# A change to a kernel

A Trainium2 kernel in Tile for eight cores. Each change is traced through the code before it is run; then its result is given, and at the end why.

## The inputs

From the reference program:

~~~python
kernel_name = 'mk_flamingo_gated_d1_seqx_r8_c3ecbb'
~~~

The reference program's inputs, by name, type and shape, before any split over the cores:

~~~text
x: bfloat16 [16, 256, 128]
ctx_512: bfloat16 [16, 64, 64]
g_xattn: bfloat16 [1]
g_ffn: bfloat16 [1]
L0_xattn_Wk: bfloat16 [128, 128]
L0_xattn_bk: bfloat16 [128]
L0_xattn_Wq: bfloat16 [128, 128]
L0_xattn_bq: bfloat16 [128]
L0_xattn_Wv: bfloat16 [128, 128]
L0_xattn_bv: bfloat16 [128]
L0_xattn_Wck: bfloat16 [64, 128]
L0_xattn_bck: bfloat16 [128]
L0_xattn_Wcq: bfloat16 [128, 128]
L0_xattn_bcq: bfloat16 [128]
L0_xattn_Wcv: bfloat16 [64, 128]
L0_xattn_bcv: bfloat16 [128]
L0_xattn_Wp: bfloat16 [128, 128]
L0_xattn_bp: bfloat16 [128]
L0_ffn_gate_w: bfloat16 [16, 128]
L0_ffn_w1: bfloat16 [16, 64, 128]
L0_ffn_w3: bfloat16 [16, 64, 128]
L0_ffn_w2: bfloat16 [16, 128, 64]
L0_ffn_sw1: bfloat16 [64, 128]
L0_ffn_sw3: bfloat16 [64, 128]
L0_ffn_sw2: bfloat16 [128, 64]
~~~

## The kernel

This version passes the check below.

~~~python
from contextlib import ExitStack
from concourse import mybir
from concourse.libnrt import CoreAddress
from concourse.replica_groups import get_dma_mask_from_physical, logical_to_physical_core_id
BF = mybir.dt.bfloat16
F32 = mybir.dt.float32
AF = mybir.ActivationFunctionType
OP = mybir.AluOpType
AX = mybir.AxisListType
ET = mybir.EngineType
SCALE = float(1.0 / 8.0 ** 0.5)
UNITS = [(0, 0), (0, 1), (1, 1), (1, 0)]
def input_shard_spec():
    eight = ("core_a", "core_b", "hbm")
    return {"x": (eight, None, None), "ctx_512": (eight, None, None)}
def kernel(tc, ins, outs):
    nc = tc.nc
    out = outs[0]
    X = {k.replace("L0_xattn_", "").replace("L0_ffn_", ""): v for k, v in ins.items()}
    with ExitStack() as es:
        es.enter_context(tc.manual_schedule())
        cst = es.enter_context(tc.sbuf_pool(name="cst", bufs=1))
        wrk = es.enter_context(tc.sbuf_pool(name="wrk", bufs=2))
        pS = es.enter_context(tc.psum_pool(name="pS", bufs=2))
        pB = es.enter_context(tc.psum_pool(name="pB", bufs=1))
        def ct(shape, dt, name):
            return cst.tile(shape, dt, name=name, tag=name)
        def spair(dt=F32, n=512):
            return pS.tile([128, 2, n], dt, name="S", tag="S")
        def bank(dt=F32, n=512):
            return pB.tile([128, n], dt, name="bk", tag="bk", bufs=2)
        xp = ct([128, 2, 2, 128], BF, "xp")
        xv = X["x"][:, :, :].rearrange("b (w p) c -> p b w c", w=2)
        W = {n: ct([64 if n in ("Wck", "Wcv") else 128, 128], BF, "t" + n)
             for n in ("Wq", "Wk", "Wv", "Wcq", "Wck", "Wcv", "Wp")}
        ctxn = ct([128, 64], BF, "ctxn")
        bcol = ct([128, 4], BF, "bcol")
        gcol = ct([128, 2], BF, "gcol")
        brow2 = ct([1, 2, 128], BF, "brow2")
        bprow = ct([1, 128], BF, "bprow")
        gn = ct([16, 128], BF, "gn")
        w1n = ct([128, 9, 128], BF, "w1n")
        w3n = ct([128, 9, 128], BF, "w3n")
        w2n = ct([128, 17, 64], BF, "w2n")
        def ldw(q, n):
            q.dma_start(out=W[n][:], in_=X[n][:, :])
        nc.sync.dma_start(out=xp[:, 0], in_=xv[:, 0])
        ldw(nc.scalar, "Wk")
        nc.sync.dma_start(out=ctxn[:], in_=X["ctx_512"][:, :, :].flatten_outer_dims())
        nc.scalar.preload_act_table_set("natural_log_exp_and_others")
        ldw(nc.sync, "Wck")
        ldw(nc.sync, "Wq")
        nc.sync.dma_start(out=brow2[:, 0, :], in_=X["bq"][:].unsqueeze(0))
        ldw(nc.sync, "Wcq")
        nc.sync.dma_start(out=brow2[:, 1, :], in_=X["bcq"][:].unsqueeze(0))
        nc.sync.dma_start(out=xp[:, 1], in_=xv[:, 1])
        ldw(nc.sync, "Wv")
        ldw(nc.sync, "Wcv")
        ldw(nc.sync, "Wp")
        nc.sync.dma_start(out=gcol[:, 0:1], in_=X["g_xattn"][:].unsqueeze(0).broadcast_to([128, 1]))
        nc.sync.dma_start(out=gcol[:, 1:2], in_=X["g_ffn"][:].unsqueeze(0).broadcast_to([128, 1]))
        for i, n in ((2, "bv"), (3, "bcv")):
            nc.sync.dma_start(out=bcol[:, i:i + 1], in_=X[n][:].unsqueeze(1))
        nc.sync.dma_start(out=bprow[:], in_=X["bp"][:].unsqueeze(0))
        nc.sync.dma_start(out=w3n[:, 0:8, :], in_=X["w3"][:, :, :].rearrange("e (q g) d -> (e q) g d", g=8))
        nc.sync.dma_start(out=w3n[0:64, 8, :], in_=X["sw3"][:, :])
        nc.sync.dma_start(out=gn[:], in_=X["gate_w"][:, :])
        nc.sync.dma_start(out=w1n[:, 0:8, :], in_=X["w1"][:, :, :].rearrange("e (q g) d -> (e q) g d", g=8))
        nc.sync.dma_start(out=w1n[0:64, 8, :], in_=X["sw1"][:, :])
        nc.sync.dma_start(out=w2n[:, 0:16, :], in_=X["w2"][:, :, :].rearrange("e d h -> d e h"))
        nc.sync.dma_start(out=w2n[:, 16, :], in_=X["sw2"][:, :])
        ident = ct([128, 128], BF, "ident")
        epst = ct([128, 2], F32, "epst")
        QQ = ct([128, 2, 4, 2, 256], BF, "QQ")
        VB = ct([128, 2, 4, 8, 18], BF, "VB")
        VC = ct([128, 2, 8, 18], BF, "VC")
        tri = ct([128, 64], BF, "tri")
        ones1 = ct([1, 256], BF, "ones1")
        NP = 4
        P = [ct([128, 2, 512], BF, f"P{k}") for k in range(NP)]
        PC = [ct([128, 2, 512], BF, f"PC{k}") for k in range(2)]
        hm = ct([128, 4], F32, "hm")
        w2T = ct([128, 9, 128], BF, "w2T")
        nc.gpsimd.memset(ident[:], 1.0)
        nc.gpsimd.affine_select(out=ident[:], in_=ident[:], pattern=[[1, 128]], compare_op=OP.is_equal,
                                fill=0.0, base=0, channel_multiplier=-1)
        nc.vector.memset(epst[:, 0:1], 1e-5)
        nc.vector.memset(epst[:, 1:2], -0.5)
        nc.vector.memset(ones1[:], 1.0)
        nc.vector.memset(QQ[:, 0], 0.0)
        nc.vector.memset(QQ[:, 1], 0.0)
        nc.gpsimd.memset(VB[:], 0.0)
        nc.gpsimd.memset(VC[:], 0.0)
        for h in range(2):
            sl = slice(64 * h, 64 * h + 64)
            nc.gpsimd.memset(VB[sl, :, :, :, 9 * h + 8:9 * h + 9], 1.0)
            nc.gpsimd.memset(VC[sl, :, :, 9 * h + 8:9 * h + 9], 1.0)
        nc.gpsimd.memset(tri[:], 1.0)
        for h in range(2):
            nc.gpsimd.affine_select(out=tri[64 * h:64 * h + 64, :], in_=tri[64 * h:64 * h + 64, :], pattern=[[1, 64]],
                                    compare_op=OP.is_ge, fill=0.0, base=0, channel_multiplier=-1)
        for k in range(NP):
            nc.gpsimd.memset(P[k][:, :, 0:64], 0.0)
        nc.gpsimd.memset(w1n[64:128, 8, :], 0.0)
        nc.gpsimd.memset(w3n[64:128, 8, :], 0.0)
        nc.gpsimd.memset(w2T[64:128, 8, :], 0.0)
        def stats(mv, w, src, tag):
            st = wrk.tile([128, 6], F32, name="st" + tag, tag="st")
            nc.vector.bn_stats(out=st[:], in_=src)
            nc.vector.bn_aggr(out=mv[:, w, :], in_=st[:])
        def rstd_pool(rs, var):
            nc.vector.tensor_scalar(out=rs, in0=var, scalar1=1e-5, scalar2=None, op0=OP.add)
            nc.gpsimd.tensor_tensor(out=rs, in0=rs, in1=epst[:, 1:2].broadcast_to(list(rs.shape)), op=OP.pow)
        def norm(dst, src, mean, rs):
            nc.vector.tensor_scalar(out=dst, in0=src, scalar1=mean, scalar2=rs, op0=OP.subtract, op1=OP.mult)
        xn = ct([128, 2, 2, 128], BF, "xn")
        xnT = ct([128, 2, 256], BF, "xnT")
        ctxT = ct([64, 128], BF, "ctxT")
        kT = ct([128, 2, 256], BF, "kT")
        qT = ct([128, 512], BF, "qT")
        KP = [ct([128, 2, 4, 2, 64], BF, f"KP{s}") for s in range(2)]
        KC = [ct([128, 2, 2, 64], BF, f"KC{s}") for s in range(2)]
        mvA = ct([128, 2, 2, 2], F32, "mvA")
        rsA = ct([128, 2, 2], F32, "rsA")
        def ln1_stats(b):
            for w in range(2):
                stats(mvA[:, b], w, xp[:, b, w, :], "a")
        def ln1_norm(b):
            for w in range(2):
                norm(xn[:, b, w, :], xp[:, b, w, :], mvA[:, b, w, 0:1], rsA[:, b, w:w + 1])
        def ln1_T(b):
            t = bank(BF, 1024)
            for w in range(2):
                nc.tensor.transpose(t[:, w * 128:w * 128 + 128], xn[:, b, w, :], ident[:])
            nc.vector.tensor_copy(xnT[:, b, :], t[:, 0:256])
        def kmask(b, s, eng):
            for h in range(2):
                eng.tensor_scalar(out=KP[s][:, b, :, h, :], in0=kT[:, b, :].rearrange("c (m k) -> c m k", k=64),
                                  scalar1=hm[:, 2 * s + h:2 * s + h + 1], scalar2=None, op0=OP.mult)
        def vproj(b):
            t = bank()
            for a in range(2):
                nc.tensor.matmul(t[:, a * 128:a * 128 + 128], lhsT=xnT[:, b, a * 128:a * 128 + 128], rhs=W["Wv"][:],
                                 start=True, stop=True)
            for h in range(2):
                for o in range(2):
                    src = t[64 * o:64 * o + 64, 0:256].rearrange("k (a p e d) -> k a p e d", a=2, e=2, d=8)[:, :, :, h, :]
                    dst = VB[64 * h:64 * h + 64, b].rearrange("k (a o) p e -> k a o p e", o=2)[:, :, o, :, 9 * h:9 * h + 8]
                    nc.vector.tensor_copy(dst, src)
        def vcproj():
            t = bank()
            nc.tensor.matmul(t[:, 0:128], lhsT=ctxT[:], rhs=W["Wcv"][:], start=True, stop=True)
            for h in range(2):
                for b in range(2):
                    src = t[64 * b:64 * b + 64, 0:128].rearrange("k (p e d) -> k p e d", e=2, d=8)[:, :, h, :]
                    nc.vector.tensor_copy(VC[64 * h:64 * h + 64, b, :, 9 * h:9 * h + 8], src)
        def qproj(b):
            t = bank()
            for j, n in enumerate(("Wq", "Wcq")):
                o = t[:, 256 * j:256 * j + 256]
                nc.tensor.matmul(o, lhsT=W[n][:], rhs=xnT[:, b, :], start=True, stop=False)
                nc.tensor.matmul(o, lhsT=brow2[:, j, :], rhs=ones1[:], start=False, stop=True)
            return t
        def qgroup(b, i):
            r = slice(32 * i, 32 * i + 32)
            return r, QQ[r, b, i].rearrange("p j q -> p (j q)")
        nctr = [0]
        class Item:
            pass
        def mk_item(u, kind, prs):
            it = Item()
            it.u, it.kind, it.prs = u, kind, prs
            return it
        def scores(it):
            b, qt = UNITS[it.u]
            q0 = 128 * qt
            S = it.S = spair()
            if it.kind == "C":
                it.P = PC[b]
                for pr in range(8):
                    i, s = pr // 2, pr % 2
                    nc.tensor.matmul(S[:, pr // 4, (pr % 4) * 128:(pr % 4) * 128 + 128],
                                     lhsT=KC[s][:, b].rearrange("c h k -> c (h k)"),
                                     rhs=QQ[:, b, i, 1, q0:q0 + 128], start=True, stop=True)
                nc.scalar.activation(out=it.P[:], in_=S[:], func=AF.Exp, scale=SCALE)
                return
            it.P = P[nctr[0] % NP]
            nctr[0] += 1
            if it.kind == "B":
                blocks = [(0, 64, 1, 64), (64, 128, 0, 0)]
                n = 320
            else:
                blocks = [(0, 64, 3, 192), (64, 128, 2, 128), (192, 128, 1, 128), (320, 128, 0, 128)]
                n = 448
            for x, pr in enumerate(it.prs):
                i, s = pr // 2, pr % 2
                for (c0, w, m, qa) in blocks:
                    nc.tensor.matmul(S[:, x, c0:c0 + w], lhsT=KP[s][:, b, m].rearrange("c h k -> c (h k)"),
                                     rhs=QQ[:, b, i, 0, qa:qa + w], start=True, stop=True)
                if it.kind == "B":
                    nc.tensor.matmul(S[:, x, 192:320], lhsT=KC[s][:, b].rearrange("c h k -> c (h k)"),
                                     rhs=QQ[:, b, i, 1, q0:q0 + 128], start=True, stop=True)
            nc.scalar.activation(out=it.P[:, :, 64:64 + n], in_=S[:, :, 0:n], func=AF.Exp, scale=SCALE)
        def mask(it, eng):
            if it.kind == "C":
                return
            mv_ = it.P[:, :, 64:192].rearrange("p i (a q) -> p i a q", q=64)
            eng.tensor_tensor(out=mv_, in0=mv_, in1=tri[:].unsqueeze(1).unsqueeze(1).broadcast_to([128, 2, 2, 64]),
                              op=OP.mult)
        Yt = {}
        def pv(it):
            b, qt = UNITS[it.u]
            if it.u not in Yt:
                Yt[it.u] = pB.tile([128, 2, 8, 18], F32, name="Y", tag="Y", bufs=1)
            Y = Yt[it.u]
            Pk = it.P
            if it.kind == "C":
                for pr in range(8):
                    nc.tensor.matmul(Y[:, 1, pr, :], lhsT=Pk[:, pr // 4, (pr % 4) * 128:(pr % 4) * 128 + 128],
                                     rhs=VC[:, b, pr, :], start=True, stop=True)
                return
            ms = [1, 0] if it.kind == "B" else [3, 2, 1, 0]
            for x, pr in enumerate(it.prs):
                for j, m in enumerate(ms):
                    nc.tensor.matmul(Y[:, 0, pr, :], lhsT=Pk[:, x, 128 * j:128 * j + 128], rhs=VB[:, b, m, pr, :],
                                     start=j == 0, stop=j == len(ms) - 1)
                if it.kind == "B":
                    nc.tensor.matmul(Y[:, 1, pr, :], lhsT=Pk[:, x, 256:384], rhs=VC[:, b, pr, :], start=True, stop=True)
        tg = ct([128, 2], F32, "tg")
        Wps = ct([128, 128], BF, "Wps")
        brow = ct([1, 128], BF, "brow")
        bvc = ct([128, 1], BF, "bvc")
        w1T = ct([128, 9, 128], BF, "w1T")
        w3T = ct([128, 9, 128], BF, "w3T")
        gT = ct([128, 16], BF, "gT")
        def gates():
            nc.scalar.activation(out=tg[:], in_=gcol[:], func=AF.Exp, scale=2.0)
            nc.vector.tensor_scalar(out=tg[:], in0=tg[:], scalar1=1.0, scalar2=None, op0=OP.add)
            nc.vector.reciprocal(tg[:], tg[:])
            nc.vector.tensor_scalar(out=tg[:], in0=tg[:], scalar1=-2.0, scalar2=1.0, op0=OP.mult, op1=OP.add)
            nc.vector.tensor_scalar(out=Wps[:], in0=W["Wp"][:], scalar1=tg[:, 0:1], scalar2=None, op0=OP.mult)
            nc.vector.tensor_tensor(out=bvc[:], in0=bcol[:, 2:3], in1=bcol[:, 3:4], op=OP.add)
        def bias_row():
            t = bank()
            nc.tensor.matmul(t[0:1, 0:128], lhsT=bvc[:], rhs=Wps[:], start=True, stop=True)
            nc.vector.scalar_tensor_tensor(out=brow[:], in0=bprow[:], scalar=tg[0:1, 0:1], in1=t[0:1, 0:128],
                                           op0=OP.mult, op1=OP.add)
        def wT(src, dst, g0, n):
            t = bank(BF, 1024)
            for g in range(n):
                nc.tensor.transpose(t[:, g * 128:g * 128 + 128], src[:, g0 + g, :], ident[:])
            nc.vector.tensor_copy(dst[:, g0:g0 + n, :].rearrange("p g c -> p (g c)"), t[:, 0:n * 128])
        def gTprep():
            t = bank(BF, 1024)
            nc.tensor.transpose(t[:, 0:16], gn[:], ident[0:16, 0:16])
            nc.vector.tensor_copy(gT[:], t[:, 0:16])
        def w2prep(part):
            t = bank(BF, 1024)
            if part < 2:
                w2v = w2n[:, 0:16, :].rearrange("d e (q g) -> d g e q", g=8)
                for g in range(4):
                    nc.tensor.transpose(t[:, g * 128:g * 128 + 128], w2v[:, 4 * part + g, :, :], ident[:])
                nc.vector.tensor_scalar(out=w2T[:, 4 * part:4 * part + 4, :].rearrange("p g c -> p (g c)"),
                                        in0=t[:, 0:512], scalar1=tg[:, 1:2], scalar2=None, op0=OP.mult)
            else:
                nc.tensor.transpose(t[0:64, 0:128], w2n[:, 16, :], ident[:])
                nc.vector.tensor_scalar(out=w2T[0:64, 8, :], in0=t[0:64, 0:128], scalar1=tg[0:64, 1:2], scalar2=None,
                                        op0=OP.mult)
        x1 = pB.tile([128, 4, 128], F32, name="x1", tag="x1", bufs=1)
        res = ct([128, 4, 128], BF, "res")
        def chain(u, last):
            b, qt = UNITS[u]
            Y = Yt[u]
            rc = wrk.tile([128, 2, 16], F32, name="rc", tag="rc")
            yn = wrk.tile([128, 2, 128], BF, name="yn", tag="yn")
            yv = Y[:].rearrange("p s a (e d) -> p s (a e) d", d=9)
            nc.vector.reciprocal(rc[:], yv[:, :, :, 8])
            nc.vector.tensor_tensor(out=yn[:].rearrange("p s (h d) -> p s h d", d=8), in0=yv[:, :, :, 0:8],
                                    in1=rc[:].unsqueeze(3).broadcast_to([128, 2, 16, 8]), op=OP.mult)
            xo = x1[:, u, :]
            nc.tensor.matmul(xo, lhsT=ident[:], rhs=xp[:, b, qt, :], start=u == 0, stop=False, skip_group_check=True)
            nc.tensor.matmul(xo, lhsT=ones1[:, 0:128], rhs=brow[:], start=False, stop=False, skip_group_check=True)
            yield
            t = bank()
            for s in range(2):
                nc.tensor.matmul(t[:, 0:128], lhsT=yn[:, s, :], rhs=ident[:], start=s == 0, stop=s == 1)
            yT = wrk.tile([128, 128], BF, name="yT", tag="yT")
            nc.vector.tensor_copy(yT[:], t[:, 0:128])
            yield
            nc.tensor.matmul(xo, lhsT=yT[:], rhs=Wps[:], start=False, stop=False, skip_group_check=True)
            mv = wrk.tile([128, 1, 2], F32, name="mv", tag="mv")
            rs = wrk.tile([128, 1], F32, name="rs", tag="rs")
            stats(mv, 0, xo, "b")
            rstd_pool(rs[:], mv[:, 0, 1:2])
            x2 = wrk.tile([128, 128], BF, name="x2", tag="x2")
            norm(x2[:], xo, mv[:, 0, 0:1], rs[:])
            yield
            t = bank(BF, 1024)
            nc.tensor.transpose(t[:, 0:128], x2[:], ident[:])
            x2T = ct([128, 128], BF, f"x2T{u}")
            nc.vector.tensor_copy(x2T[:], t[:, 0:128])
            yield
            lg = bank()
            nc.tensor.matmul(lg[:, 0:16], lhsT=x2T[:], rhs=gT[:], start=True, stop=True)
            m8 = wrk.tile([128, 8], F32, name="m8", tag="m8")
            sh = wrk.tile([128, 16], F32, name="sh", tag="sh")
            ex = wrk.tile([128, 16], F32, name="ex", tag="ex")
            th = wrk.tile([128, 16], F32, name="th", tag="th")
            sm = wrk.tile([128, 1], F32, name="sm", tag="sm")
            nc.vector.max(out=m8[:], in_=lg[:, 0:16])
            nc.vector.tensor_scalar(out=sh[:], in0=lg[:, 0:16], scalar1=m8[:, 0:1], scalar2=None, op0=OP.subtract)
            if u < 2:
                nc.scalar.activation(out=ex[:], in_=sh[:], func=AF.Exp)
            else:
                den = wrk.tile([128, 16], F32, name="den", tag="den")
                nc.scalar.activation(out=ex[:], in_=sh[:], func=AF.Tanh, scale=0.5)
                nc.vector.tensor_scalar(out=den[:], in0=ex[:], scalar1=-1.0, scalar2=1.0, op0=OP.mult, op1=OP.add)
                nc.vector.reciprocal(den[:], den[:])
                nc.vector.scalar_tensor_tensor(out=ex[:], in0=ex[:], scalar=1.0, in1=den[:], op0=OP.add, op1=OP.mult)
            yield
            nc.vector.scalar_tensor_tensor(out=th[:], in0=lg[:, 0:16], scalar=m8[:, 3:4], in1=ex[:], op0=OP.is_ge,
                                           op1=OP.mult, accum_out=sm[:])
            nc.vector.reciprocal(sm[:], sm[:])
            cmb = wrk.tile([128, 16, 8], BF, name="cmb", tag="cmb")
            nc.vector.tensor_scalar(out=cmb[:], in0=th[:].unsqueeze(2).broadcast_to([128, 16, 8]), scalar1=sm[:],
                                    scalar2=None, op0=OP.mult)
            yield
            t = bank()
            nc.tensor.matmul(t[:, 0:128], lhsT=cmb[:].rearrange("p e r -> p (e r)"), rhs=ident[:], start=True, stop=True)
            cB = ct([128, 128], BF, f"cB{u}")
            nc.vector.tensor_copy(cB[:], t[:, 0:128])
            yield
            h3 = [bank(), bank()]
            uu = ct([128, 9, 128], BF, f"uu{u}")
            for k in range(2):
                for g in range(4):
                    nc.tensor.matmul(h3[k][:, g * 128:g * 128 + 128], lhsT=w3T[:, 4 * k + g, :], rhs=x2T[:],
                                     start=True, stop=True)
                nc.vector.tensor_tensor(out=uu[:, 4 * k:4 * k + 4, :], in0=h3[k][:].rearrange("p (g t) -> p g t", g=4),
                                        in1=cB[:].unsqueeze(1).broadcast_to([128, 4, 128]), op=OP.mult)
                if not last:
                    yield
            t = bank()
            nc.tensor.matmul(t[:, 0:128], lhsT=w3T[:, 8, :], rhs=x2T[:], start=True, stop=True)
            nc.vector.tensor_copy(uu[:, 8, :], t[:, 0:128])
            done[u] = (x2T, uu)
            yield
        done = {}
        sil = {}
        def moe_h1(u):
            x2T, uu = done[u]
            S = spair()
            for g in range(8):
                nc.tensor.matmul(S[:, g // 4, (g % 4) * 128:(g % 4) * 128 + 128], lhsT=w1T[:, g, :], rhs=x2T[:],
                                 start=True, stop=True)
            t = bank()
            nc.tensor.matmul(t[:, 0:128], lhsT=w1T[:, 8, :], rhs=x2T[:], start=True, stop=True)
            sl = wrk.tile([128, 9, 128], BF, name="sil", tag="sil")
            nc.scalar.activation(out=sl[:, 0:8, :].rearrange("p (b g) c -> p b (g c)", b=2), in_=S[:], func=AF.Silu)
            nc.scalar.activation(out=sl[:, 8, :], in_=t[:, 0:128], func=AF.Silu)
            sil[u] = sl
        def moe_out(u, eng):
            x2T, uu = done[u]
            act = wrk.tile([128, 9, 128], BF, name="act", tag="act")
            for g0, n in ((0, 4), (4, 5)):
                eng.tensor_tensor(out=act[:, g0:g0 + n, :], in0=uu[:, g0:g0 + n, :], in1=sil[u][:, g0:g0 + n, :],
                                  op=OP.mult)
                for g in range(g0, g0 + n):
                    nc.tensor.matmul(x1[:, u, :], lhsT=act[:, g, :], rhs=w2T[:, g, :], start=False, stop=g == 8,
                                     skip_group_check=True)
            nc.vector.tensor_copy(res[:, u, :], x1[:, u, :])
        ev0 = ct([128, 8, 3, 128], BF, "ev0")
        ev1 = ct([128, 8, 128], BF, "ev1")
        items = []
        for u, (b, qt) in enumerate(UNITS):
            if qt == 0:
                items += [mk_item(u, "B", (2 * k, 2 * k + 1)) for k in range(4)]
            else:
                items += [mk_item(u, "C", ())] + [mk_item(u, "A", (2 * k, 2 * k + 1)) for k in range(4)]
        t = bank(BF, 1024)
        nc.tensor.transpose(t[0:64, 0:128], ctxn[:], ident[:])
        ln1_stats(0)
        nc.scalar.activation(out=rsA[:, 0], in_=mvA[:, 0, :, 1], func=AF.Ln, bias=epst[:, 0:1])
        nc.scalar.activation(out=rsA[:, 0], in_=rsA[:, 0], func=AF.Exp, scale=-0.5)
        nc.vector.tensor_copy(ctxT[:], t[0:64, 0:128])
        nc.vector.reduce_sum(
            out=hm[:], in_=ident[:].rearrange("p (i j d) -> p j i d", j=4, d=8), axis=AX.XY)
        ln1_norm(0)
        tkc = bank()
        nc.tensor.matmul(tkc[:, 0:128], lhsT=W["Wck"][:], rhs=ctxT[:], start=True, stop=True)
        for s in range(2):
            for h in range(2):
                nc.scalar.activation(out=KC[s][:, :, h, :], in_=tkc[:, 0:128].rearrange("c (b k) -> c b k", k=64),
                                     func=AF.Copy, scale=hm[:, 2 * s + h:2 * s + h + 1])
        ln1_T(0)
        t = bank()
        nc.tensor.matmul(t[:, 0:256], lhsT=W["Wk"][:], rhs=xnT[:, 0, :], start=True, stop=True)
        tq = qproj(0)
        nc.vector.tensor_copy(kT[:, 0, :], t[:, 0:256])
        for i in range(2):
            r, dst = qgroup(0, i)
            nc.scalar.copy(dst, tq[r, :])
        kmask(0, 0, nc.vector)
        kmask(0, 1, nc.vector)
        for i in range(2, 4):
            r, dst = qgroup(0, i)
            nc.vector.tensor_copy(dst, tq[r, :])
        def kproj1():
            t = bank()
            nc.tensor.matmul(t[:, 0:256], lhsT=W["Wk"][:], rhs=xnT[:, 1, :], start=True, stop=True)
            nc.vector.tensor_copy(kT[:, 1, :], t[:, 0:256])
            kmask(1, 0, nc.vector)
            kmask(1, 1, nc.vector)
        def qproj1():
            t = qproj(1)
            nc.vector.tensor_copy(qT[:], t[:])
            for i in range(4):
                r, dst = qgroup(1, i)
                nc.vector.tensor_copy(dst, qT[r, :])
        fill = {
            1: [lambda: vproj(0), vcproj],
            2: [lambda: ln1_stats(1), lambda: rstd_pool(rsA[:, 1], mvA[:, 1, :, 1])],
            4: [lambda: ln1_norm(1), gates],
            5: [lambda: ln1_T(1), bias_row],
            6: [kproj1, lambda: vproj(1)],
            7: [qproj1],
            8: [gTprep, lambda: wT(w3n, w3T, 0, 4)],
            9: [lambda: wT(w3n, w3T, 4, 5)],
            10: [lambda: wT(w1n, w1T, 0, 4)],
            11: [lambda: wT(w1n, w1T, 4, 5)],
            12: [lambda: w2prep(0)],
            13: [lambda: w2prep(1)],
            14: [lambda: w2prep(2)],
        }
        chains = []
        tail_start = len(items)
        with tc.collective(replica_groups=[list(range(8))], shared_outs=[ev0[:], ev1[:]], sems=2) as cc:
            for k, it in enumerate(items):
                scores(it)
                mask(it, nc.gpsimd)
                if k >= 2:
                    pv(items[k - 2])
                for c in chains:
                    next(c, None)
                for f in fill.get(k, []):
                    f()
                if k - 2 in (3, 8, 13):
                    c = chain({3: 0, 8: 1, 13: 2}[k - 2], False)
                    next(c)
                    chains.append(c)
            pv(items[-2])
            pv(items[-1])
            c3 = chain(3, True)
            next(c3)
            c1, c2 = chains[1], chains[2]
            moe_h1(0)
            next(c3)
            next(c1, None)
            next(c2, None)
            next(c3)
            next(c1, None)
            next(c2, None)
            moe_out(0, nc.gpsimd)
            next(c3)
            next(c1, None)
            next(c2, None)
            next(c1, None)
            next(c2, None)
            next(c3)
            moe_h1(1)
            next(c2, None)
            next(c3)
            moe_out(1, nc.gpsimd)
            next(c2, None)
            for _ in c2:
                pass
            next(c3)
            moe_h1(2)
            for _ in c3:
                pass
            moe_out(2, nc.gpsimd)
            moe_h1(3)
            ov = out[:, :, :].rearrange("(r b) (w p) c -> p b w r c", b=2, w=2)
            def send(idx):
                src = (res[:, 0:3, :], res[:, 3, :])[idx]
                dst = (ev0, ev1)[idx]
                for arm in tc.SwitchCoreId([ET.Pool, ET.SP]):
                    r = arm.logical % 8
                    base = arm.logical - r
                    ph = [logical_to_physical_core_id(base + k, arm.node_id_4) for k in range(8)]
                    if r != 0:
                        tgt = CoreAddress.from_physical(ph[0])
                        cc.remote_dma(dst[:, r], src, remote_sem=cc.sems[idx],
                                      pid=tgt.pnc, routing_id=tgt.rid,
                                      dma_engine_mask=get_dma_mask_from_physical(ph[r], ph[0]))
                    else:
                        for x, u in enumerate(((0, 1, 2), (3,))[idx]):
                            b, qt = UNITS[u]
                            nc.sync.dma_start(out=ov[:, b, qt, 0], in_=res[:, u, :])
                        if idx == 0:
                            cc.wait_entry_barrier(synchronizes=[ev0[:], ev1[:]])
                        tot = sum(bin(get_dma_mask_from_physical(ph[k], ph[0])).count("1") for k in range(1, 8))
                        cc.wait_inc(cc.sems[idx], tot, acquire=[dst[:]])
                        for x, u in enumerate(((0, 1, 2), (3,))[idx]):
                            b, qt = UNITS[u]
                            src1 = ev0[:, 1:8, x, :] if idx == 0 else ev1[:, 1:8, :]
                            nc.sync.dma_start(out=ov[:, b, qt, 1:8], in_=src1)
            send(0)
            moe_out(3, nc.vector)
            send(1)
~~~

## The check

Each version is built for the chip and then run in the instruction-level simulator with its race detector on. The run must end, and the outputs must be finite and agree with the reference within bounds. A version can fail by a data race, a semaphore race, a deadlock, NaN or inf, wrong values, a read of memory that it has not written, or a refusal by the build. The simulator fills memory that was never written with NaN and refuses most reads of bytes that still belong to an earlier tile. Tile gives a tile its slot at its first write; tiles of one tag take their slots in the order in which the code first writes them, while other ready work may be reordered; a deadlock over slots is found when the kernel is built.

## Change 1, to the kernel above

~~~diff
--- before.py
+++ after.py
@@ -45,15 +45,15 @@
         def ldw(q, n):
             q.dma_start(out=W[n][:], in_=X[n][:, :])
         nc.sync.dma_start(out=xp[:, 0], in_=xv[:, 0])
-        ldw(nc.scalar, "Wk")
-        nc.sync.dma_start(out=ctxn[:], in_=X["ctx_512"][:, :, :].flatten_outer_dims())
+        nc.scalar.dma_start(out=ctxn[:], in_=X["ctx_512"][:, :, :].flatten_outer_dims())
+        nc.sync.dma_start(out=xp[:, 1], in_=xv[:, 1])
+        ldw(nc.scalar, "Wck")
         nc.scalar.preload_act_table_set("natural_log_exp_and_others")
-        ldw(nc.sync, "Wck")
+        ldw(nc.sync, "Wk")
         ldw(nc.sync, "Wq")
         nc.sync.dma_start(out=brow2[:, 0, :], in_=X["bq"][:].unsqueeze(0))
         ldw(nc.sync, "Wcq")
         nc.sync.dma_start(out=brow2[:, 1, :], in_=X["bcq"][:].unsqueeze(0))
-        nc.sync.dma_start(out=xp[:, 1], in_=xv[:, 1])
         ldw(nc.sync, "Wv")
         ldw(nc.sync, "Wcv")
         ldw(nc.sync, "Wp")
@@ -74,7 +74,7 @@
         QQ = ct([128, 2, 4, 2, 256], BF, "QQ")
         VB = ct([128, 2, 4, 8, 18], BF, "VB")
         VC = ct([128, 2, 8, 18], BF, "VC")
-        tri = ct([128, 64], BF, "tri")
+        neg = ct([128, 2, 64], BF, "neg")
         ones1 = ct([1, 256], BF, "ones1")
         NP = 4
         P = [ct([128, 2, 512], BF, f"P{k}") for k in range(NP)]
@@ -88,19 +88,20 @@
         nc.vector.memset(epst[:, 1:2], -0.5)
         nc.vector.memset(ones1[:], 1.0)
         nc.vector.memset(QQ[:, 0], 0.0)
-        nc.vector.memset(QQ[:, 1], 0.0)
+        nc.gpsimd.memset(neg[:], 0.0)
+        for h in range(2):
+            o = neg[64 * h:64 * h + 64]
+            nc.gpsimd.affine_select(out=o, in_=o, pattern=[[0, 2], [1, 64]], compare_op=OP.is_ge, fill=-1e30, base=0,
+                                    channel_multiplier=-1)
         nc.gpsimd.memset(VB[:], 0.0)
         nc.gpsimd.memset(VC[:], 0.0)
         for h in range(2):
             sl = slice(64 * h, 64 * h + 64)
             nc.gpsimd.memset(VB[sl, :, :, :, 9 * h + 8:9 * h + 9], 1.0)
             nc.gpsimd.memset(VC[sl, :, :, 9 * h + 8:9 * h + 9], 1.0)
-        nc.gpsimd.memset(tri[:], 1.0)
-        for h in range(2):
-            nc.gpsimd.affine_select(out=tri[64 * h:64 * h + 64, :], in_=tri[64 * h:64 * h + 64, :], pattern=[[1, 64]],
-                                    compare_op=OP.is_ge, fill=0.0, base=0, channel_multiplier=-1)
         for k in range(NP):
             nc.gpsimd.memset(P[k][:, :, 0:64], 0.0)
+        nc.gpsimd.memset(QQ[:, 1], 0.0)
         nc.gpsimd.memset(w1n[64:128, 8, :], 0.0)
         nc.gpsimd.memset(w3n[64:128, 8, :], 0.0)
         nc.gpsimd.memset(w2T[64:128, 8, :], 0.0)
@@ -111,8 +112,8 @@
         def rstd_pool(rs, var):
             nc.vector.tensor_scalar(out=rs, in0=var, scalar1=1e-5, scalar2=None, op0=OP.add)
             nc.gpsimd.tensor_tensor(out=rs, in0=rs, in1=epst[:, 1:2].broadcast_to(list(rs.shape)), op=OP.pow)
-        def norm(dst, src, mean, rs):
-            nc.vector.tensor_scalar(out=dst, in0=src, scalar1=mean, scalar2=rs, op0=OP.subtract, op1=OP.mult)
+        def norm(dst, src, mean, rs, eng=nc.vector):
+            eng.tensor_scalar(out=dst, in0=src, scalar1=mean, scalar2=rs, op0=OP.subtract, op1=OP.mult)
         xn = ct([128, 2, 2, 128], BF, "xn")
         xnT = ct([128, 2, 256], BF, "xnT")
         ctxT = ct([64, 128], BF, "ctxT")
@@ -125,9 +126,9 @@
         def ln1_stats(b):
             for w in range(2):
                 stats(mvA[:, b], w, xp[:, b, w, :], "a")
-        def ln1_norm(b):
+        def ln1_norm(b, eng):
             for w in range(2):
-                norm(xn[:, b, w, :], xp[:, b, w, :], mvA[:, b, w, 0:1], rsA[:, b, w:w + 1])
+                norm(xn[:, b, w, :], xp[:, b, w, :], mvA[:, b, w, 0:1], rsA[:, b, w:w + 1], eng)
         def ln1_T(b):
             t = bank(BF, 1024)
             for w in range(2):
@@ -194,19 +195,15 @@
                 n = 448
             for x, pr in enumerate(it.prs):
                 i, s = pr // 2, pr % 2
-                for (c0, w, m, qa) in blocks:
+                for j, (c0, w, m, qa) in enumerate(blocks):
                     nc.tensor.matmul(S[:, x, c0:c0 + w], lhsT=KP[s][:, b, m].rearrange("c h k -> c (h k)"),
-                                     rhs=QQ[:, b, i, 0, qa:qa + w], start=True, stop=True)
+                                     rhs=QQ[:, b, i, 0, qa:qa + w], start=j == 0, stop=False, skip_group_check=True)
                 if it.kind == "B":
                     nc.tensor.matmul(S[:, x, 192:320], lhsT=KC[s][:, b].rearrange("c h k -> c (h k)"),
-                                     rhs=QQ[:, b, i, 1, q0:q0 + 128], start=True, stop=True)
+                                     rhs=QQ[:, b, i, 1, q0:q0 + 128], start=False, stop=False, skip_group_check=True)
+                nc.tensor.matmul(S[:, x, 0:128], lhsT=ident[:], rhs=neg[:].rearrange("p a q -> p (a q)"),
+                                 start=False, stop=True, skip_group_check=True)
             nc.scalar.activation(out=it.P[:, :, 64:64 + n], in_=S[:, :, 0:n], func=AF.Exp, scale=SCALE)
-        def mask(it, eng):
-            if it.kind == "C":
-                return
-            mv_ = it.P[:, :, 64:192].rearrange("p i (a q) -> p i a q", q=64)
-            eng.tensor_tensor(out=mv_, in0=mv_, in1=tri[:].unsqueeze(1).unsqueeze(1).broadcast_to([128, 2, 2, 64]),
-                              op=OP.mult)
         Yt = {}
         def pv(it):
             b, qt = UNITS[it.u]
@@ -374,7 +371,7 @@
         items = []
         for u, (b, qt) in enumerate(UNITS):
             if qt == 0:
-                items += [mk_item(u, "B", (2 * k, 2 * k + 1)) for k in range(4)]
+                items += [mk_item(u, "B", prs) for prs in ((0, 2), (4, 6), (1, 3), (5, 7))]
             else:
                 items += [mk_item(u, "C", ())] + [mk_item(u, "A", (2 * k, 2 * k + 1)) for k in range(4)]
         t = bank(BF, 1024)
@@ -385,7 +382,10 @@
         nc.vector.tensor_copy(ctxT[:], t[0:64, 0:128])
         nc.vector.reduce_sum(
             out=hm[:], in_=ident[:].rearrange("p (i j d) -> p j i d", j=4, d=8), axis=AX.XY)
-        ln1_norm(0)
+        ln1_norm(0, nc.vector)
+        ln1_stats(1)
+        rstd_pool(rsA[:, 1], mvA[:, 1, :, 1])
+        ln1_norm(1, nc.gpsimd)
         tkc = bank()
         nc.tensor.matmul(tkc[:, 0:128], lhsT=W["Wck"][:], rhs=ctxT[:], start=True, stop=True)
         for s in range(2):
@@ -393,51 +393,64 @@
                 nc.scalar.activation(out=KC[s][:, :, h, :], in_=tkc[:, 0:128].rearrange("c (b k) -> c b k", k=64),
                                      func=AF.Copy, scale=hm[:, 2 * s + h:2 * s + h + 1])
         ln1_T(0)
-        t = bank()
-        nc.tensor.matmul(t[:, 0:256], lhsT=W["Wk"][:], rhs=xnT[:, 0, :], start=True, stop=True)
+        tk = bank()
+        nc.tensor.matmul(tk[:, 0:256], lhsT=W["Wk"][:], rhs=xnT[:, 0, :], start=True, stop=True)
         tq = qproj(0)
-        nc.vector.tensor_copy(kT[:, 0, :], t[:, 0:256])
-        for i in range(2):
+        def kdirect(s, h, eng):
+            dst = KP[s][:, 0, :, h, :]
+            src = tk[:, 0:256].rearrange("c (m k) -> c m k", k=64)
+            sc = hm[:, 2 * s + h:2 * s + h + 1]
+            if eng is nc.scalar:
+                nc.scalar.activation(out=dst, in_=src, func=AF.Copy, scale=sc)
+            else:
+                eng.tensor_scalar(out=dst, in0=src, scalar1=sc, scalar2=None, op0=OP.mult)
+        def q0ev(i, eng):
             r, dst = qgroup(0, i)
-            nc.scalar.copy(dst, tq[r, :])
-        kmask(0, 0, nc.vector)
-        kmask(0, 1, nc.vector)
-        for i in range(2, 4):
-            r, dst = qgroup(0, i)
-            nc.vector.tensor_copy(dst, tq[r, :])
+            if eng is nc.scalar:
+                nc.scalar.copy(dst, tq[r, :])
+            else:
+                eng.tensor_copy(dst, tq[r, :])
+        kdirect(0, 0, nc.scalar)
+        kdirect(0, 1, nc.vector)
+        q0ev(0, nc.scalar)
+        q0ev(1, nc.vector)
+        q0ev(3, nc.scalar)
+        q0ev(2, nc.vector)
+        kdirect(1, 0, nc.vector)
+        kdirect(1, 1, nc.vector)
         def kproj1():
             t = bank()
             nc.tensor.matmul(t[:, 0:256], lhsT=W["Wk"][:], rhs=xnT[:, 1, :], start=True, stop=True)
             nc.vector.tensor_copy(kT[:, 1, :], t[:, 0:256])
             kmask(1, 0, nc.vector)
-            kmask(1, 1, nc.vector)
+            kmask(1, 1, nc.gpsimd)
         def qproj1():
             t = qproj(1)
             nc.vector.tensor_copy(qT[:], t[:])
             for i in range(4):
                 r, dst = qgroup(1, i)
-                nc.vector.tensor_copy(dst, qT[r, :])
+                (nc.vector if i < 2 else nc.gpsimd).tensor_copy(dst, qT[r, :])
         fill = {
             1: [lambda: vproj(0), vcproj],
-            2: [lambda: ln1_stats(1), lambda: rstd_pool(rsA[:, 1], mvA[:, 1, :, 1])],
-            4: [lambda: ln1_norm(1), gates],
-            5: [lambda: ln1_T(1), bias_row],
-            6: [kproj1, lambda: vproj(1)],
-            7: [qproj1],
-            8: [gTprep, lambda: wT(w3n, w3T, 0, 4)],
-            9: [lambda: wT(w3n, w3T, 4, 5)],
+            2: [lambda: ln1_T(1)],
+            3: [kproj1],
+            4: [qproj1, gates],
+            5: [bias_row],
+            6: [lambda: vproj(1)],
+            7: [lambda: wT(w3n, w3T, 0, 4)],
+            8: [lambda: wT(w3n, w3T, 4, 5)],
+            9: [gTprep],
             10: [lambda: wT(w1n, w1T, 0, 4)],
-            11: [lambda: wT(w1n, w1T, 4, 5)],
-            12: [lambda: w2prep(0)],
-            13: [lambda: w2prep(1)],
-            14: [lambda: w2prep(2)],
+            12: [lambda: wT(w1n, w1T, 4, 5)],
+            14: [lambda: w2prep(0)],
+            15: [lambda: w2prep(1)],
+            16: [lambda: w2prep(2)],
         }
         chains = []
         tail_start = len(items)
         with tc.collective(replica_groups=[list(range(8))], shared_outs=[ev0[:], ev1[:]], sems=2) as cc:
             for k, it in enumerate(items):
                 scores(it)
-                mask(it, nc.gpsimd)
                 if k >= 2:
                     pv(items[k - 2])
                 for c in chains:
~~~

### Trace

1. Hunks in the diff's order.
 - DMA: `ctxn` and `Wck` move to the scalar queue, `Wk` to sync, and `xp[:, 1]` moves earlier.
 - `tri` [128,64] is replaced by `neg` [128,2,64] BF.
 - Memsets: `QQ[:, 1]` moves to gpsimd; `neg` is filled by memset plus two `affine_select` calls; the `tri` lines go.
 - `norm` and `ln1_norm` take an engine.
 - `scores`: start flags change, and a matmul of `ident` with `neg` is added on `S[:, x, 0:128]`. `mask` is removed.
 - Unit B pairs become (0,2), (4,6), (1,3), (5,7).
 - Batch 1's LN1 statistics and norm move ahead of the loop, the norm on gpsimd.
 - K for batch 0 goes from bank `tk` straight into `KP`; `kT[:, 0]` is no longer written. Q evacuation is split over scalar and vector.
 - `kmask(1, 1)` and two `QQ` copies go to gpsimd.
 - `fill` is renumbered. The `mask` call leaves the loop.

2. DMA moves. Each destination is still written once by the same source, and only queue and position change. The readers (`ln1_stats(1)`, the `tkc` matmul, the `tk` matmul) come after those loads in the code. Closed.

3. `neg`. For half h, the select keeps 0.0 where q − k ≥ 0 and puts −1e30 elsewhere, with pattern [[0,2],[1,64]] giving [64,2,64], the shape of `o`. The old `tri` used the same step −1 per partition within the same 64-row slice. −1e30 is finite in bf16, since bf16 has fp32's exponent range. In the product with `ident`, off-diagonal terms are 0 × −1e30, which is zero, so no NaN. Exp of about −3.5e29 saturates to zero. Closed.

4. Do columns 0:128 of S hold just the diagonal blocks? Kind B: columns 0:64 are m=1 with q 64..127; columns 64:128 are the first 64 queries of m=0. Kind A: 0:64 are m=3 with q 192..255; 64:128 are m=2 with q 128..191. The old mask covered P columns 64:192, which are S columns 0:128. Same set.

5. Does the changed start pattern keep the sums right? `S` is [128,2,512] F32, so each x is one 2 KiB bank. The first block (j=0) starts with `start=j == 0`, which clears the bits of the whole bank on all four quadrants, as the Trainium skill's PSUM page states for `first_mm`. Blocks at 64:192 and later then find clear bits and overwrite. The kind B context block at 192:320 also overwrites. The `neg` matmul then finds bits set on 0:128 and adds. The exp reads 0:320 or 0:448, all written. Closed.

6. Unit B's new pairs. `pv` uses `it.prs` for both P slot x and Y column pr, so the reordering is consistent; the four pairs cover 0..7 once. `chain(0)` is created after `pv(items[3])`, at k=5, when all eight are in Y.

7. `kdirect`. `dst` is [128,4,64] and `src` is [128,4,64]. The four calls cover s, h in {0,1}; `q0ev` covers i = 0, 1, 3, 2. `hm` is written before by `reduce_sum`. Scalar and vector share the `tk` bank, and the semaphores are generated from tile accesses, so same-bank accesses are ordered. All reads of `tk` and `tq` come before the next `bank()` in the code, so the two `bk` slots turn over. `kT[:, 0]` has no reader left. Closed.

8. Gpsimd operands. `ln1_norm(1)` reads `xp`, `mvA`, `rsA`; `kmask(1, 1)` reads `kT`; the `QQ` copies read `qT`. All are SBUF, so the skill's ban on GpSimd in PSUM is respected. The `rsA[:, 1]` pow precedes its reader in the code.

9. The `fill` table against its consumers. In iteration k the order is: scores, pv(k−2), `for c in chains: next(c, None)`, then `for f in fill.get(k, [])`, then a new chain. Fills of k thus come after the chain steps of k.
 - `ln1_T(1)` at 2, `kproj1` at 3, `qproj1` at 4: first use by scores of unit 2 at k=9. Good.
 - `gates` at 4 and `bias_row` at 5: chain 0's first step runs at the end of k=5, after the fills, and reads `brow`. Good.
 - `vproj(1)` at 6: first use by pv(9) or pv(10), at k=11 or later. Good.
 - `w3T` at 7 and 8: see the next step. `w1T` at 10, 12 and `w2T` at 14 to 16: used only after the loop. Good.

10. Is `gT` ready? Chain 0's segments, counted by `yield`: segment 0 (rc, yn, xo with `brow`) at k=5; segment 1 (yT) at k=6; segment 2 (xo, stats, x2) at k=7; segment 3 (x2T) at k=8; segment 4 at k=9, which issues `nc.tensor.matmul(lg[:, 0:16], lhsT=x2T[:], rhs=gT[:], ...)`. The first `w3T` use is segment 7 at k=12, which is fine. The only writer of `gT` is `nc.vector.tensor_copy(gT[:], t[:, 0:16])` inside `gTprep`, and the table now has `9: [gTprep]`. At k=9 the chain loop comes first, so the `lg` matmul is traced before the copy. Before the change `8: [gTprep, ...]` placed it one iteration earlier, just in time.

11. Can anything still put the write first? Dependencies are taken from the trace: a reader traced before the writer becomes a write-after-read edge, so the copy is held behind the matmul. `gT` is `ct([128, 16], BF, "gT")`, with no memset and no DMA. Its slot comes at first write, which has not happened. So chain 0's router logits read 128×16 bf16 values that nobody wrote. Chains 1 to 3 reach segment 4 later (chain 1 at k=14) and are fine.

12. Weighing. Mask, accumulation, engine moves and pools hold. The `gT` order is fixed by Python and does not depend on timing, so it should be met on every schedule. The first sign should be the read of unwritten `gT`; NaN in unit 0's routing would only follow if that read went through, and a refusal at build over a tile with no slot is a lesser possibility. Forecast: failure by a read of never-written memory.

Verdict before the run: it reads memory that it has not written, or goes out of bounds (chance of passing: 3 in 100).

### Result

The version read memory that it had not written, or went out of bounds.

~~~text
concourse.bass_interp.WorkerFailure: Worker process crashed during simulation: 1 (exit code 1), 2 (exit code 1), 3 (exit code 1), 4 (exit code 1), 5 (exit code 1), 6 (exit code 1), 7 (exit code 1), 8 (exit code 1)
Worker 1 raised RuntimeError: Attempt to read data for sbuf tensor gT_209 (id: 55) accessed memory that's uninitialized
(The other workers' errors are in this exception's `raised`, and on stderr.)
~~~

## Trying a fix

Steps 10 and 11 found this. The message's `gT_209`, read uninitialized on workers 1 to 8, is `gT`: chain 0's `lg` matmul at k=9 precedes the copy that `9: [gTprep]` issues. `gTprep` must run by k=8; the other fills already precede their readers.

~~~diff
--- before.py
+++ after.py
@@ -439,6 +439,5 @@
             6: [lambda: vproj(1)],
             7: [lambda: wT(w3n, w3T, 0, 4)],
-            8: [lambda: wT(w3n, w3T, 4, 5)],
-            9: [gTprep],
+            8: [gTprep, lambda: wT(w3n, w3T, 4, 5)],
             10: [lambda: wT(w1n, w1T, 0, 4)],
             12: [lambda: wT(w1n, w1T, 4, 5)],
~~~

The copy into `gT` is now issued one iteration before chain 0's `lg` matmul, so all four chains read a written tile. The two `bk` slots still turn over: at k=8 both fills finish with their banks at once, and no bank falls between `lg` at k=9 and its last read at k=10. The remaining risk is a later fault, hidden so far, in the tail or in the accuracy of the masked scores; the recount shows none. Chance of passing: 93 in 100.

The patched version passed the check.

The run confirms that the fault is gone and that the earlier `gTprep` passes the check; the patched version was not run on a chip. The patch cures the fault by putting the writer ahead of its reader. It gives up only the later place of `gTprep` in the table; every other line of the change stays. No hunk was tested alone, so the pass proves none of them separately. The message shows the read of `gT_209` for worker 1 only; of the other seven it prints the exit code alone, so the read on workers 2 to 8 is inferred from the shared code.

## Why change 1 failed

The rule that decides the case is that Tile orders accesses by the code's order: a copy issued after a read of the same tile becomes the later one, and supplies nothing to that read. It comes from the trace of the code and the simulator's message. Before the change, `8: [gTprep, ...]` protected these lines.

A chip would compute wrong values (not run): unit 0's router logits would come from whatever SBUF held at `gT`.

The trace in hindsight. The forecast was right. Step 10 decided it by counting chain 0's segments against the order inside one iteration; step 11 turned that into an unwritten read.

The result settles step 12's doubt whether the build would refuse first: the simulator ran and reported the read. The patched version leaves the mask, start-flag and engine changes as they were, and together they pass the check.

To carry over. When preparation work is rescheduled in a table of fills that runs beside generators, count the generator's steps to each buffer's first read, and check whether fills or generator steps go first within the shared iteration.
